# A change to a kernel

A Trainium2 kernel in raw Bass. Each change is traced through the code before it is run; then its result is given, and at the end why.

## The inputs

From the reference program:

~~~python
kernel_name = 'mk_cond_seq_d2_seqx_r4_4821d2'
~~~

The reference program's inputs, by name, type and shape:

~~~text
x: float32 [8, 512, 256]
cond_256: float32 [8, 64]
L0_cond_norm_w: float32 [256, 64]
L0_cond_up_w: float32 [2048, 256]
L0_cond_down_w: float32 [256, 1024]
L1_cond_attn_gamma_w: float32 [256, 64]
L1_cond_attn_beta_w: float32 [256, 64]
L1_cond_W_q: float32 [256, 256]
L1_cond_W_k: float32 [256, 256]
L1_cond_W_v: float32 [256, 256]
L1_cond_W_o: float32 [256, 256]
L1_cond_attn_alpha_w: float32 [256, 64]
L1_cond_ffn_gamma_w: float32 [256, 64]
L1_cond_ffn_beta_w: float32 [256, 64]
L1_cond_gate_w: float32 [1024, 256]
L1_cond_hidden_w: float32 [1024, 256]
L1_cond_out_w: float32 [256, 1024]
L1_cond_out_b: float32 [256]
L1_cond_ffn_alpha_w: float32 [256, 64]
~~~

## The kernel

This version passes the check below. Parts that the changes do not touch are left out, as marked.

~~~python
import concourse.bass as bass
from concourse import mybir
from contextlib import ExitStack
def cond_seq_kernel(nc, x_tok, xT, condT, vec_wT, up_wT, down_wT, wqT, wkT, wvT, woT, gate_wT, hidden_wT,
                    out_wT, out_b, out):
    f32 = mybir.dt.float32
    f32r = mybir.dt.float32r
    bf16 = mybir.dt.bfloat16
    ALU = mybir.AluOpType
    ACT = mybir.ActivationFunctionType
    AX = mybir.AxisListType
    P = 128
    B = condT.shape[1]
    C = condT.shape[0]
    D = vec_wT.shape[2]
    KD = D // P
    S = xT.shape[0] * P // B
# ... lines 18 to 20 left out
    NH = gate_wT.shape[1] // P
    HD = 16
    G = 4
    J = 4
    GP = G // 2
# ... lines 26 to 29 left out
    PARTS = ((0, 0), (0, 1), (1, 0))
    ROWS = 3 * HD
    SROWS = ROWS + 2
    ctx = ExitStack()
    with ctx:
        def sb(stack, name, shape, dt=f32, side="left"):
            return stack.enter_context(nc.sbuf_tensor(name, shape, dt, side=side))
        def sem(name):
            return ctx.enter_context(nc.semaphore(name))
# ... lines 39 to 43 left out
        single = [ctx.enter_context(nc.psum_tensor(f"bank{i}", [P, W], f32)) for i in range(6)]
        raw_pair = ctx.enter_context(nc.psum_tensor("raw_pair", [P, 2, W], f32))
        psum = [s[:] for s in single] + [raw_pair[:, half, :] for half in range(2)]
# ... lines 47 to 51 left out
        gate_w = [sb(ctx, f"gate_w{i}", [P, KD, NH * P], f32r) for i in range(2)]
        hidden_w = [sb(ctx, f"hidden_w{i}", [P, KD, NH * P], f32r) for i in range(2)]
        out_w = [sb(ctx, f"out_w{i}", [P, NH, D], f32r) for i in range(2)]
# ... lines 55 to 76 left out
        rowmax = sb(ctx, "rowmax", [P, J * T])
        shift = sb(ctx, "shift", [P, 2 * J * T], f32r)
        shift_rows = sb(ctx, "shift_rows", [P, 2 * J * T])
# ... lines 80 to 84 left out
        out_st = up_st[:, 1, :].rearrange("p (k n) -> p k n", k=NH)
# ... lines 86 to 106 left out
        late = [(q_st, wq, wqT), (k_st, wk, wkT), (v_st, wv, wvT), (o_st, wo, woT),
                (hidden_st, hidden_w, hidden_wT), (out_st, out_w, out_wT), (gate_st, gate_w, gate_wT)]
        WO = 3
        CHUNKS = [slice(FF, FF + W), slice(0, W), slice(FF + W, FF + 2 * W), slice(W, 2 * W)]
# ... lines 111 to 149 left out
        pair_full = [sem("bank_a_full"), sem("bank_b_full")]
        pair_free = [sem("bank_a_free"), sem("bank_b_free")]
        q_in_high = sem("q_in_high")
        q_in_low = sem("q_in_low")
        f_in_high = sem("f_in_high")
        f_in_copied = sem("f_in_copied")
        f_in_low = sem("f_in_low")
        qk_high = sem("qk_high")
        stacked = [sem(f"stacked{m}") for m in range(2)]
        raw_full = sem("raw_full")
        raw_read = sem("raw_read")
        raw_one_full = sem("raw_one_full")
        raw_one_read = sem("raw_one_read")
        shift_high = sem("shift_high")
# ... lines 164 to 169 stand in the diff
        o_read = sem("o_read")
        norm_steps = sem("norm_steps")
        on_done = sem("on_done")
        on_high = sem("on_high")
        on_low = sem("on_low")
        x2_done = [sem(f"x2_done{m}") for m in range(2)]
        square3_done = sem("square3_done")
# ... lines 177 to 183 left out
        prod_low = sem("prod_low")
# ... lines 185 to 194 left out
        CREDIT2 = {pair_free[0]: 1, pair_free[1]: 1, raw_read: 1, exp_done: 1, pv_done: 2, o_read: 1, on_low: 1,
                   shift_loaded: 1, prod_low: 1, q_in_low: 1, f_in_low: 2,
                   x2_done[0]: 1, x2_done[1]: 1, y_done: 2, y_stored[0]: 1, y_stored[1]: 1}
        def credited(s, value):
            return value + CREDIT1.get(s, CREDIT2.get(s, 0))
# ... lines 200 to 223 left out
        gate_bank = psum[0:2]
        val_bank = psum[2:4]
        down_bank = psum[5]
        xn_bank = psum[4]
# ... lines 228 to 350 left out
        def pe_tile(pe, n):
            def up(j, part, bank, col, free, full):
# ... lines 353 to 356 left out
                steps = [(a, w, k) for k in range(KD) for a, w in PARTS]
                for i, (a, w, k) in enumerate(steps):
                    last = nc.tensor.matmul(bank[j][:], xs_part[a][:, m % 2, k, :],
                                            up_w[w][:, k, col + j * W:col + (j + 1) * W],
                                            start=(i == 0), stop=(i == len(steps) - 1))
# ... lines 362 to 383 left out
        def dve_tile(dve, n):
# ... lines 385 to 392 left out
            def gate(j):
# ... lines 394 to 401 left out
            if live(n, UP):
                gate(0)
# ... lines 404 to 409 left out
            if live(n, UP):
                m = n - UP
                gate(1)
# ... lines 413 to 446 left out
        def load_late_sp(sp, numbers):
            for n in numbers:
                dst, _, src = late[n]
# ... lines 450 to 470 left out
        def late_high_act(act, i):
            n, part = PIECES[i]
            src, dst, _ = late[n]
            act.wait_ge(weight_loaded[n], 2 * J * 16 if n == WO else 16)
            nc.scalar.activation(piece(dst[0], part), piece(src, part), ACT.Copy).then_inc(high_done, 1)
        def late_low_pool(pool, i):
            n, part = PIECES[i]
            src, dst, _ = late[n]
# ... lines 479 to 484 left out
        def xf_of(c):
            return (xa_part, xf_part)[(c + 1) % 2]
# ... lines 487 to 502 left out
        def constants_pool(pool):
            for s, value in list(CREDIT1.items()) + list(CREDIT2.items()):
# ... lines 505 to 511 left out
        def vector_pe(v, k):
            return nc.tensor.matmul(psum[7][:, (v * KD + k) * B:(v * KD + k + 1) * B],
# ... lines 514 to 519 left out
        def vectors_pe(pe):
# ... lines 521 to 526 left out
            for v in range(2):
                last = nc.tensor.matmul(psum[6][0:B, v * D:(v + 1) * D], cond_sb[:], vec_w[:, 5 + v, :],
                                        start=True, stop=True)
            last.then_inc(vectors_done, 1)
        def mean_pe(pe):
            pe.wait_ge(consts_ready, 4)
            pe.wait_ge(down_steps, 1)
            nc.tensor.matmul(psum[5][:, 0:1], ones[:], absum[:], start=True, stop=True).then_inc(mean_summed, 1)
        def vectors_view():
            return psum[7][:, 0:5 * KD * B].rearrange("p (v b) -> p b v", b=B)
# ... lines 537 to 544 left out
        def alphas_dve(dve):
            dve.wait_ge(vectors_done, 3)
            dve.wait_ge(small_loaded, 16 * 2)
            nc.vector.tensor_copy(alpha_sb[:, 0:2, :], psum[6][0:B, :].rearrange("b (a n) -> b a n", a=2)) \
# ... lines 549 to 561 left out
        def down_mean_dve(dve):
            dve.wait_ge(mean_summed, 1)
            nc.vector.tensor_scalar(mean[:], psum[5][:, 0:1], 1.0 / (FF * D), 1e-5, ALU.mult, ALU.max) \
# ... lines 565 to 578 left out
        def phase1_program(eng, tile_step, before):
            for n in range(STEPS):
                before(eng, n)
# ... lines 582 to 587 left out
        HALF_BANK = (psum[3], psum[2])
# ... lines 589 to 592 left out
        def before_sp(sp, n):
            if n == 0:
                load_up_sp(sp, (0,))
            elif n == 1:
                load_up_sp(sp, (1, 2, 3))
            elif n == 2:
                load_down_sp(sp)
                load_late_sp(sp, (0, 1, 2, 3))
            elif n == 3:
                sp.wait_ge(up_low, len(CHUNKS))
                load_late_sp(sp, (4, 5))
            elif n == T + 2:
                sp.wait_ge(down_steps, 6)
                load_late_sp(sp, (6,))
            elif n == 2 * T:
                store_alphas_sp(sp)
            elif n == XA_AT:
# ... lines 610 to 612 left out
            elif n == XA_NEXT_AT:
# ... lines 614 to 617 left out
            elif n >= B * T:
                shift_part_sp(sp, 0, 0, n - B * T)
            elif 0 <= n - STACK_AT < 4:
                sp.wait_ge(stack_ones, 2)
                for w, half, r in STACK_SP[2 * (n - STACK_AT):2 * (n - STACK_AT) + 2]:
                    sp.wait_ge(pair_free[w], credited(pair_free[w], 1))
                    stack_dma(sp, 0, 0, w, half, r)
        def before_act(act, n):
# ... lines 626 to 628 left out
            elif n == 1:
# ... lines 630 to 637 left out
            for w in range(2):
                if n == QK_AT[w] + 1:
                    act.wait_ge(alpha_stored, 16)
                    qk_act(act, 0, w, 0, psum[6 + w])
# ... lines 642 to 656 left out
        def before_pe(pe, n):
            if n == 0:
                scale_pe(pe)
            for w in range(2):
                if n == QK_AT[w]:
                    pe.wait_ge(par_ready, 2)
                    pe.wait_ge(alpha_done, 3)
                    qk_pe(pe, 0, 0, w, 0, psum[6 + w])
# ... lines 665 to 667 left out
        def drain_fill_pe(pe):
            for i in range(DRAIN_FILL):
                nc.tensor.matmul(psum[0][:], wo[0][:, i % GP, 0:P], wo[1][:, 0:2, :].rearrange("p g n -> p (g n)"),
                                 start=(i == 0), stop=(i == DRAIN_FILL - 1))
        def before_dve(dve, n):
# ... lines 673 to 675 left out
            elif n == 1:
                for i in range(1, len(CHUNKS)):
                    up_low_dve(dve, i)
            elif n == STORE:
                vectors_dve(dve)
                alphas_dve(dve)
            for w in range(2):
                if n == QK_AT[w] + 1:
                    qk_dve(dve, 0, w, 0, psum[6 + w])
# ... lines 685 to 690 left out
        hid = [sb(ctx, f"hid{i}", [P, NH, S], f32r) for i in range(2)]
        v_ext = sb(ctx, "v_ext", [P, T, G * J, HD + 1])
        probs = sb(ctx, "probs", [P, 2 * J, S])
# ... lines 694 to 697 left out
        x2 = sb(ctx, "x2", [P, T, D])
        o_sb = sb(ctx, "o_sb", [P, S])
        o_tok = sb(ctx, "o_tok", [P, S])
        o_pair = sb(ctx, "o_pair", [P, S])
        inv_sum = sb(ctx, "inv_sum", [P, S // 32, 1])
        ss3 = sb(ctx, "ss3", [P, T])
        ms3 = sb(ctx, "ms3", [P, T])
# ... lines 705 to 712 stand in the diff
        RAWS = 2 * T
        AHEAD = RAWS + 3
        HALVES = 2 * G * T
        SHIFTS = 8 * 16
        STACK = 12 * 16
        RESERVED = NH - 2
        def staging(m, w, early=False):
            if m == 0 or early:
                return split[:, 2 + w, :], split[:, 6 + w, :]
            return hid[0][:, RESERVED + w, :], hid[1][:, RESERVED + w, :]
        PROJECTION = [(a, m, k) for k in range(KD) for a, m in PARTS]
        def qk_pe(pe, c, m, w, use, bank=None):
            bank = ab[w] if bank is None else bank
            pe.wait_ge(q_in_low, credited(q_in_low, c + 1))
            pe.wait_ge(pair_free[w], credited(pair_free[w], use))
            weight = (wq, wk)[w]
            for i, (a, wp, k) in enumerate(PROJECTION):
                last = nc.tensor.matmul(bank[:], weight[wp][:, k, m * P:(m + 1) * P], xa_of(c)[a][:, k, :],
                                        start=(i == 0), stop=(i == 5))
            last.then_inc(pair_full[w], 1)
        def qk_act(act, m, w, use, bank=None, early=False):
            bank = ab[w] if bank is None else bank
            act.wait_ge(pair_full[w], use + 1)
            nc.scalar.activation(staging(m, w, early)[0], bank[:], ACT.Copy, scale=SOFTMAX_SCALE if w == 0 else 1.0) \
                .then_inc(qk_high, 1)
        def qk_dve(dve, m, w, n, bank=None, early=False):
            bank = ab[w] if bank is None else bank
            dve.wait_ge(qk_high, n + w + 1)
            high, low = staging(m, w, early)
            nc.vector.scalar_tensor_tensor(low, bank[:], SOFTMAX_SCALE if w == 0 else 1.0, high.bitcast(f32),
                                           ALU.mult, ALU.subtract).then_inc(pair_free[w], 1)
        def stacks_of(b, m):
            if (b, m) == (1, 0):
                return hid[0][:, 2:2 + G, :], hid[1][:, 2:2 + G, :]
            return q_stack[:, G * m:G * (m + 1), :], k_stack[:, G * m:G * (m + 1), :]
        def stack_dma(eng, c, m, w, half, r, early=False):
# ... lines 749 to 752 left out
        def stack_sp(sp, c, m, uses, scores=None, all_rows=False, early=False):
            for w in range(2):
                sp.wait_ge(pair_free[w], credited(pair_free[w], uses[w] + 1))
                if scores is not None:
# ... lines 757 to 760 left out
        def stack_act(act, c, m, half, use, scores=None):
            act.wait_ge(pair_free[1], credited(pair_free[1], use + 1))
            if scores is not None:
# ... lines 764 to 766 left out
        def v_pe(pe, c, m, use):
            pe.wait_ge(q_in_low, credited(q_in_low, c + 1))
            pe.wait_ge(pair_free[m], credited(pair_free[m], use))
            for t in range(HALF):
                tok = (m * HALF + t) * P
                for i, (a, wp, k) in enumerate(PROJECTION):
                    last = nc.tensor.matmul(ab[m][:, t * D:(t + 1) * D], xa_of(c)[a][:, k, tok:tok + P],
                                            wv[wp][:, k, :], start=(i == 0), stop=(i == 5))
            last.then_inc(pair_full[m], 1)
        def v_act(act, c, m, use):
            act.wait_ge(pv_done, credited(pv_done, c * 16))
            act.wait_ge(pair_full[m], use + 1)
            nc.scalar.activation(v_ext[:, m * HALF:(m + 1) * HALF, :, 0:HD],
                                 ab[m][:].rearrange("p (t h d) -> p t h d", t=HALF, d=HD), ACT.Copy) \
                .then_inc(pair_free[m], 1)
        AHEAD_FIRST = AHEAD + 1
        LAST_PAUSE = 5
        def raw_of(b, h, ffn):
# ... lines 785 to 789 left out
            return raw_at(b, h + AHEAD_FIRST) if h < HALVES - (AHEAD_FIRST - AHEAD) else None
        def raw_at(b, n):
            return b + n // (RAWS * G), n % (RAWS * G) // RAWS, n % RAWS
        def raw_pe(pe, b, g, e, half):
            slot, qt = 2 * (g % 2) + e // T, e % T
            q_rows, k_rows = stacks_of(b, g // 2)
# ... lines 796 to 799 left out
            rows = slice(64 * half, 64 * half + ROWS)
            mm = nc.tensor.matmul(raw_pair[:, half, :], q_rows[rows, slot, qt * P:(qt + 1) * P],
                                  k_rows[rows, slot, :], start=True, stop=True)
            if half == 0:
                mm.then_inc(raw_full, 1)
        def raw_half_pe(pe, b, g, e, half, n):
            slot, qt = 2 * (g % 2) + e // T, e % T
            q_rows, k_rows = stacks_of(b, g // 2)
            before = b * (RAWS * G) + RAWS * g + e
# ... lines 809 to 812 left out
            else:
                pe.wait_ge(raw_read, credited(raw_read, before))
            rows = slice(64 * half, 64 * half + ROWS)
            nc.tensor.matmul(raw_pair[:, half, :], q_rows[rows, slot, qt * P:(qt + 1) * P],
                             k_rows[rows, slot, :], start=True, stop=True) \
# ... lines 818 to 826 left out
        def shift_dve(dve, b, g):
            n = J * T
# ... lines 829 to 836 left out
        def shift_dma(eng, b, g, part, i):
            row = ROWS + part
            dst = stacks_of(b, g // 2)[0][row:row + 65:64, 2 * (g % 2):2 * (g % 2) + 2, :].rearrange("h s (q i r) -> h s q i r", q=T, r=32)
            first = 32 * i + J * T * part
            eng.dma_start(dst[:, :, :, i, :].bitcast(f32), shift_rows[first:first + J * T, :]) \
# ... lines 842 to 849 left out
                for i in range((P // 32, second)[part]):
                    shift_dma(sp, b, g, part, i)
        def shift_act(act, b, g):
            act.wait_ge(shift_turned, b * G + (g + 1))
            for i in range(P // 64, P // 32):
                shift_dma(act, b, g, 1, i)
        def score_pe(pe, b, g, kt, j):
# ... lines 857 to 874 stand in the diff
                pe.wait_ge(pair_free[m], credited(pair_free[m], v_use[m] + 1))
            pe.wait_ge(exp_done, credited(exp_done, b * 64 + (16 * g + J * (kt + 1))))
            if kt == 0:
                pe.wait_ge(o_read, credited(o_read, b * G + g))
            for j in range(J):
                last = nc.tensor.matmul(o_bank[32 * j:32 * j + HD + 1, :], v_ext[:, kt, J * g + j, :],
                                        probs[:, (kt % 2) * J + j, :], start=(kt == 0), stop=(kt == T - 1))
# ... lines 882 to 903 left out
        def normalise_act(act, b, gp, wo_use=None):
            act.wait_ge(on_done, b * GP + (gp + 1))
            if wo_use is not None:
                act.wait_ge(pair_free[1], credited(pair_free[1], wo_use + 1))
# ... lines 908 to 912 left out
        def bank_view(m):
            return ab[m][:].rearrange("p (t n) -> p t n", t=HALF)
        def halves(tile, m):
            return tile[:, m * HALF:(m + 1) * HALF, :]
        def by_tiles(tile):
            return tile[:].rearrange("p (t n) -> p t n", t=HALF)
        def wo_pe(pe, c, t, use):
            m = t // HALF
            if t == 0:
                pe.wait_ge(on_low, credited(on_low, c * GP + GP))
            if t % HALF == 0:
                pe.wait_ge(pair_free[m], credited(pair_free[m], use))
            steps = [(a, wp, gp) for gp in range(GP) for a, wp in PARTS]
            for i, (a, wp, gp) in enumerate(steps):
                last = nc.tensor.matmul(ab[m][:, (t % HALF) * D:(t % HALF + 1) * D],
                                        split[:, 4 * a + gp, t * P:(t + 1) * P], wo[wp][:, gp, :],
                                        start=(i == 0), stop=(i == len(steps) - 1))
            if t % HALF == HALF - 1:
                last.then_inc(pair_full[m], 1)
        def wo_dve(dve, c, m, use):
            dve.wait_ge(aalpha_loaded, (c + 1) * 16)
            dve.wait_ge(pair_full[m], use + 1)
            dve.wait_ge(y_done, credited(y_done, 2 * c - 1 + m))
            nc.vector.tensor_tensor(by_tiles(scratch[m]), bank_view(m),
                                    aalpha[:].unsqueeze(1).broadcast_to([P, HALF, D]), ALU.mult) \
                .then_inc(pair_free[m], 1)
        def x2_dve(dve, c, m, use, rows=None):
            dve.wait_ge(x1_loaded, (c + 1) * 16)
            if rows is None:
                dve.wait_ge(y_stored[m], credited(y_stored[m], c * 16))
            dve.wait_ge(pair_free[m], credited(pair_free[m], use + 1))
            nc.vector.tensor_tensor(halves(rows or x2, m), halves(x1_in, m), by_tiles(scratch[m]), ALU.add) \
                .then_inc(x2_done[m], 1)
        def squares_act(act, c, m, rows=None, junk=None):
            act.wait_ge(x2_done[m], credited(x2_done[m], c + 1))
            for t in range(m * HALF, (m + 1) * HALF):
                last = nc.scalar.activation((junk or scratch[m])[:, (t % HALF) * D:(t % HALF + 1) * D], (rows or x2)[:, t, :],
# ... lines 950 to 958 left out
        def scaled_wo_pool(pool, step):
            halves_of = [x_in[:, 2 * n:2 * n + 2, :, :].rearrange("p t k n -> p t (k n)") for n in range(2)]
            scale = aalpha[:].unsqueeze(1).broadcast_to([P, GP, D])
            if step < 2:
                pool.wait_ge(aalpha_loaded, B * 16)
                nc.gpsimd.tensor_tensor(halves_of[step], wo[step][:].bitcast(f32), scale, ALU.mult) \
                    .then_inc(alpha_product, 1)
            elif step == 2:
# ... lines 967 to 980 left out
        def normed_dve(dve, c, rows=None, normed=None):
            dve.wait_ge(rstd3_done, c + 1)
            for t in range(HALF):
                last = nc.vector.tensor_scalar((normed or normed_rows)(t), (rows or x2)[:, t, :], rstd3[:, t:t + 1], None, ALU.mult)
            last.then_inc(xn3_done, 1)
        def normed_act(act, c, rows=None, normed=None):
            act.wait_ge(rstd3_done, c + 1)
            for t in range(HALF, T):
                last = nc.scalar.activation((normed or normed_rows)(t), (rows or x2)[:, t, :], ACT.Copy,
                                            scale=rstd3[:, t:t + 1])
            last.then_inc(xn3_done, 1)
        def bias_pool(pool, c, rows=None):
            pool.wait_ge(fbias_loaded, (c + 1) * 16)
            pool.wait_ge(xn3_done, 2 * c + 2)
            rows = rows or x2
            nc.gpsimd.tensor_tensor(rows[:], rows[:], fbias[:].unsqueeze(1).broadcast_to([P, T, D]), ALU.add) \
                .then_inc(x2_biased, 1)
        def xf_pe(pe, c, use, normed=None):
            pe.wait_ge(xn3_done, 2 * c + 2)
            for k in (0, 1) if normed else (1, 0):
                pe.wait_ge(pair_free[k], credited(pair_free[k], use[k]))
                for t in range(T):
                    last = nc.tensor.transpose(ab[k][:, t * P:(t + 1) * P], (normed or normed_rows)(t)[:, k * P:(k + 1) * P],
                                               ident[:])
                last.then_inc(pair_full[k], 1)
        def affine_dve(dve, c):
            nc.vector.tensor_copy(affine[:], par[:, c, FGAM:FGAM + 2 * KD]).then_inc(affine_ready, 1)
        def xf_dve(dve, c, use):
            dve.wait_ge(pair_free[1], credited(pair_free[1], use[1] + 1))
            nc.vector.tensor_copy(xf_of(c)[0][:, 1, :].rearrange("p (t n) -> p t n", t=T), x_in[:, :, 1, :]) \
                .then_inc(f_in_copied, 1)
        def affine_rows_act(act, c, k):
            nc.scalar.activation(x_in[:, :, k, :], ab[k][:].rearrange("p (t n) -> p t n", t=T), ACT.Identity,
                                 bias=affine[:, KD + k:KD + k + 1], scale=affine[:, k:k + 1]).then_inc(pair_free[k], 1)
        def rounded_rows_act(act, c, k):
            nc.scalar.activation(xf_of(c)[0][:, k, :], ab[k][:], ACT.Identity,
                                 bias=affine[:, KD + k:KD + k + 1], scale=affine[:, k:k + 1]) \
                .then_inc((f_in_high, f_in_copied)[k], 1)
        def xf_act(act, c, use, splits):
            act.wait_ge(affine_ready, c + 1)
            act.wait_ge(q_in_low, credited(q_in_low, splits))
            act.wait_ge(pair_full[1], use[1] + 1)
            affine_rows_act(act, c, 1)
            act.wait_ge(pair_full[0], use[0] + 1)
            rounded_rows_act(act, c, 0)
            affine_rows_act(act, c, 0)
        def last_xf_act(act, c, use):
            act.wait_ge(affine_ready, c + 1)
            act.wait_ge(q_in_low, credited(q_in_low, B))
            act.wait_ge(pair_full[0], use[0] + 1)
            rounded_rows_act(act, c, 0)
            affine_rows_act(act, c, 0)
        def xf_pool(pool, c, use, order):
            for k in order:
                pool.wait_ge(pair_free[k], credited(pair_free[k], use[k] + 1))
                if k == 1:
                    pool.wait_ge(f_in_copied, c + 1)
                nc.gpsimd.tensor_tensor(xf_of(c)[1][:, k, :].rearrange("p (t n) -> p t n", t=T), x_in[:, :, k, :],
# ... lines 1039 to 1045 stand in the diff
            pe.wait_ge(f_in_copied, c + 1)
            pe.wait_ge(pair_free[n], credited(pair_free[n], use + (max(f - 1, 0) if spare else f)))
            weight = (gate_w, hidden_w)[n]
            for i, (a, wp, k) in enumerate([(a, wp, k) for a, wp in PARTS for k in order]):
                if n == 0 and f == 0 and a == 1:
                    pe.wait_ge(f_in_low, credited(f_in_low, KD * c + (order.index(k) + 1)))
                last = nc.tensor.matmul(work_bank(n, f, spare)[:], weight[wp][:, k, f * P:(f + 1) * P], xf_of(c)[a][:, k, :],
                                        start=(i == 0), stop=(i == 5))
            last.then_inc(pair_full[n], 1)
        def gate_act(act, c, f, use, spare=False):
            act.wait_ge(pair_full[0], use + (f + 1))
            if f > 0:
                act.wait_ge(pair_free[1], credited(pair_free[1], use + f))
            nc.scalar.activation(scratch[0][:], work_bank(0, f, spare)[:], ACT.Tanh, scale=0.5).then_inc(tanh_done, 1)
        def gate_dve(dve, c, f, spare=False):
            dve.wait_ge(tanh_done, c * NH + (f + 1))
            nc.vector.scalar_tensor_tensor(scratch[0][:], scratch[0][:], 1.0, work_bank(0, f, spare)[:], ALU.add, ALU.mult) \
                .then_inc(pair_free[0], 1)
        def product_dve(dve, c, f, use, spare=False):
            dve.wait_ge(pair_free[0], credited(pair_free[0], use + (f + 1)))
            dve.wait_ge(prod_low, credited(prod_low, c * NH + f))
            dve.wait_ge(pair_full[1], use + (f + 1))
            nc.vector.scalar_tensor_tensor(scratch[1][:], scratch[0][:], 0.5, work_bank(1, f, spare)[:], ALU.mult, ALU.mult) \
                .then_inc(pair_free[1], 1)
        def product_act(act, c, f, use, staged):
            if f == RESERVED:
                act.wait_ge(stacked[1], staged * STACK)
            act.wait_ge(pair_free[1], credited(pair_free[1], use + (f + 1)))
            nc.scalar.activation(hid[0][:, f, :], scratch[1][:], ACT.Copy).then_inc(prod_high, 1)
        def product_pool(pool, c, f):
            pool.wait_ge(prod_high, c * NH + (f + 1))
            nc.gpsimd.tensor_tensor(hid[1][:, f, :], scratch[1][:], hid[0][:, f, :].bitcast(f32), ALU.subtract) \
# ... lines 1078 to 1085 stand in the diff
            for i in range(half * n, half * n + n):
                a, wp, f = steps[i]
                last = nc.tensor.matmul(ab[m][:, (t % HALF) * D:(t % HALF + 1) * D], hid[a][:, f, t * P:(t + 1) * P],
# ... lines 1089 to 1094 stand in the diff
            dve.wait_ge(pair_full[m], use + 1)
            nc.vector.tensor_tensor(by_tiles(scratch[m]), bank_view(m),
                                    fscale[:].unsqueeze(1).broadcast_to([P, HALF, D]), ALU.mult).then_inc(pair_free[m], 1)
        def out_pool(pool, c, m, use):
            pool.wait_ge(x2_biased, c + 1)
            pool.wait_ge(pair_free[m], credited(pair_free[m], use + 1))
# ... lines 1101 to 1107 stand in the diff
        def plan(ffn, following):
            table = [[] for _ in range(HALVES)]
            if ffn:
                table[0] = [("qk", 1, 0), ("qk", 1, 1)]
                for m in range(2):
                    table[V_AT[m]] = [("v", m)]
            else:
                table[0] = [("v", 0)]
                table[3] = [("v", 1)]
            if following:
                for w in range(2):
                    table[(QK0_AT if ffn else QK0_FIRST)[w]] = [("qk", 0, w)]
            if ffn:
                table[WO_AT] = [("wo", 0), ("wo", 1)]
                table[WO_AT + 1] = [("wo", 2), ("wo", 3)]
                table[XF_AT] = [("xf",)]
                for f in range(NH):
# ... lines 1125 to 1136 stand in the diff
                orders = ["qk1", "v", "wo"] + qk0 + ["xf"], ["qk1", "wo", "v", "xf"] + qk0
            else:
                orders = ["v"] + qk0, ["v"] + qk0
            at = {stage: tuple(order.index(stage) for order in orders) for stage in orders[0]}
            n = len(orders[0])
            at["hidden"] = n
            at["out"] = n + NH
            return at, (n + NH + 1 if ffn else n)
# ... lines 1145 to 1150 left out
        def fill_behind_pe(pe, u, at):
            pe.wait_ge(pair_free[1], credited(pair_free[1], u + at["xf"][1] + 1))
            for i in range(FILL):
                nc.tensor.matmul(ab[1][:], wo[0][:, i % GP, 0:P], wo[1][:, 0:2, :].rearrange("p g n -> p (g n)"),
                                 start=(i == 0), stop=(i == FILL - 1))
        def fill_last_pe(pe, h, u, at):
            if h == LAST_FILLS[0]:
                pe.wait_ge(pair_free[0], credited(pair_free[0], u + at["wo"][0] + 1))
            for i in range(LAST_FILL):
                nc.tensor.matmul(ab[0][:], wo[0][:, i % GP, 0:P], wo[1][:, 0:2, :].rearrange("p g n -> p (g n)"),
                                 start=(i == 0), stop=(i == LAST_FILL - 1))
        def fill_pe(pe, h, u, at, count):
            if h == FILL_NEXT:
                pe.wait_ge(pair_free[0], credited(pair_free[0], u + at["qk0"][0] + 1))
            for i in range(count):
                nc.tensor.matmul(ab[0][:], wo[0][:, i % GP, 0:P], wo[1][:, 0:2, :].rearrange("p g n -> p (g n)"),
# ... lines 1167 to 1171 left out
        def excursion_pe(pe, b, h, ffn, following):
            g, kt = h // 2 // T, h // 2 % T
            raws = raw_of(b, h, ffn) is not None
            if raws:
                rb, rg, e = raw_of(b, h, ffn)
            for x in range(2):
                score_pe(pe, b, g, kt, 2 * (h % 2) + x)
                if raws and ffn:
# ... lines 1180 to 1185 stand in the diff
                if not ffn and h == 1:
                    pe.wait_ge(pair_free[1], credited(pair_free[1], 2))
                excursion_pe(pe, b, h, ffn, following)
                if not ffn and h == 2:
                    turn_pe(pe, B * T - 1)
                if not ffn and h == 3:
                    pe.wait_ge(xa_done, credited(xa_done, B * T))
                n = h // 2
                if h % 2 == 0 and (n > 0 or ffn):
                    pb, pg = last_of(b, n // T) if n % T == 0 else (b, n // T)
                    values_pe(pe, pb, pg, (n - 1) % T, both(u, at["v"]) if n in (1, 1 + HALF) else None)
                if not ffn and not table[h] and (h % 2 == 1 and h > 1 or h in LONG_FILLS):
                    fill_pe(pe, h, u, at, LONG_FILLS.get(h, FILL))
                if not following and h == XF_AT + 1:
                    fill_behind_pe(pe, u, at)
                if not following and h in LAST_FILLS:
                    fill_last_pe(pe, h, u, at)
                for p in table[h]:
                    if p[0] == "qk":
                        qk_pe(pe, b if p[1] == 1 else b + 1, p[1], p[2], u + at[f"qk{p[1]}"][p[2]])
                    elif p[0] == "v":
                        v_pe(pe, b, p[1], u + at["v"][p[1]])
                    elif p[0] == "wo":
# ... lines 1209 to 1223 stand in the diff
                    elif p[0] == "qk" and p[1:] != (1, 0):
                        if not ffn and p[2] == 0:
                            act.wait_ge(stacked[1], STACK)
                        qk_act(act, p[1], p[2], u + at[f"qk{p[1]}"][p[2]])
                if ffn and h == V_AT[1] + 1:
                    v_act(act, b, 1, u + at["v"][1])
                for x in range(2):
                    exp_act(act, b, g, kt, 2 * (h % 2) + x)
                if not following and h in (14, 22):
                    shift_act(act, b, h // 8 + 1)
                for p in done:
                    if p[0] == "hidden":
                        product_act(act, b - 1, p[1], u + at["hidden"], b + 1)
                        if not following and p[1] == 3:
# ... lines 1238 to 1251 left out
                if following > 1 and h == SPLIT_NEXT:
# ... lines 1253 to 1258 left out
                if ffn and h == WO_AT + 3:
                    normed_act(act, b - 1)
                if ffn and h == XF_AT:
                    xf_act(act, b - 1, both(u, at["xf"]), b + 2 if following else b + 1)
                if ffn and following and h in (TO_STACK, TO_STACK + 1):
                    stack_act(act, b + 1, 0, h - TO_STACK, u + at["qk0"][1], b * 64 + 32)
        def dve_batch(dve, b, u, ffn, following):
# ... lines 1266 to 1272 stand in the diff
                    elif ffn and p == ("qk", 0, 0):
                        qk_dve(dve, 0, 0, 4 * b + 4)
                    elif p[0] == "wo" and p[1] % HALF == HALF - 1:
                        wo_dve(dve, b - 1, p[1] // HALF, u + at["wo"][p[1] // HALF])
                        if p[1] == T - 1:
                            x2_dve(dve, b - 1, 1, u + at["wo"][1])
                    elif p[0] == "hidden":
                        product_dve(dve, b - 1, p[1], u + at["hidden"])
                    elif p[0] == "out" and p[1] % HALF == HALF - 1 and p[2] == 1:
                        out_dve(dve, b - 1, p[1] // HALF, u + at["out"])
# ... lines 1283 to 1287 left out
                if h < HALVES and raw_of(b, h, ffn) is not None:
# ... lines 1289 to 1303 left out
                for p in done:
                    if p[0] == "gate":
                        gate_dve(dve, b - 1, p[1])
                    elif p == ("qk", 1, 1):
                        qk_dve(dve, 1, 1, 4 * b + 2)
                    elif not ffn and p == ("qk", 0, 0):
                        qk_dve(dve, 0, 0, 4 * b + 4)
                if h < HALVES and h % 8 == 0 and (g > 0 or ffn):
# ... lines 1312 to 1315 left out
                    qk_dve(dve, 1, 0, 4 * b + 2)
                if h == 0 and ffn:
                    turn_dve(dve, b - 1, GP - 1)
                if h % 8 == 1 and g > 0:
                    divide_dve(dve, b, g - 1)
                if h % 8 == 2 and g == 2:
                    turn_dve(dve, b, 0)
        def pool_batch(pool, b, u, ffn, following):
# ... lines 1324 to 1330 stand in the diff
                    normalise_pool(pool, b, 0)
                if following > 1 and h == SPLIT_NEXT:
                    split_xa_pool(pool, b + 2)
                if ffn and h == WO_AT + 3:
                    rstd_pool(pool, b - 1)
                if ffn and h == XF_AT:
                    xf_pool(pool, b - 1, both(u, at["xf"]), (1, 0))
                    bias_pool(pool, b - 1)
                for p in done:
                    if p[0] == "hidden":
                        product_pool(pool, b - 1, p[1])
                        if not following and p[1] < 4:
                            scaled_wo_pool(pool, p[1])
                    elif p[0] == "out" and p[1] % HALF == HALF - 1 and p[2] == 1:
                        out_pool(pool, b - 1, p[1] // HALF, u + at["out"])
# ... lines 1346 to 1353 left out
        def sp_store(sp, c):
            for m in range(2):
                sp.wait_ge(y_done, credited(y_done, 2 * c + (m + 1)))
                sp.dma_start(out[c, m * HALF * P:(m + 1) * HALF * P, :].rearrange("(t p) n -> p t n", p=P),
                             halves(x2, m)).then_inc(y_stored[m], 16)
        def sp_batch(sp, b, u, ffn, following):
            at = uses(ffn, following)[0]
# ... lines 1361 to 1366 left out
            if ffn:
                sp.wait_ge(f_in_low, credited(f_in_low, b * KD))
# ... lines 1369 to 1371 left out
            if following > 1:
# ... lines 1373 to 1377 left out
            if ffn:
                shift_sp(sp, b, 2, P // 32 if following else P // 64)
            if ffn and following:
# ... lines 1381 to 1383 left out
            shift_sp(sp, b, 3, P // 32 if following else P // 64)
            if following:
# ... lines 1386 to 1390 left out
        LAST_BANKS = (psum[2], psum[5], psum[6], psum[7])
# ... lines 1392 to 1408 left out
        def act_before(act):
# ... lines 1410 to 1415 left out
            nc.scalar.activation(exp_junk[:], minus_half[:, 0:1], ACT.Exp)
# ... lines 1417 to 1421 left out
        def act_after(act):
# ... lines 1423 to 1427 left out
            for f in range(NH):
# ... lines 1429 to 1439 left out
        def pool_after(pool):
# ... lines 1441 to 1444 left out
            for f in range(NH):
# ... lines 1446 to 1459 left out
        LAST_WO_BANKS = (psum[6], psum[7], psum[3], psum[1])
        def last_wo_pe(pe, gp, part):
            for t in range(T):
                a, wp = part
                last = nc.tensor.matmul(LAST_WO_BANKS[t][:, 0:D], split[:, 4 * a + gp, t * P:(t + 1) * P], wo[wp][:, gp, :],
                                        start=(gp == 0 and part == PARTS[0]), stop=(gp == GP - 1 and part == PARTS[-1]))
                if gp == GP - 1 and part == PARTS[-1]:
                    last.then_inc(last_wo_full, 1)
        def last_x2_dve(dve, t):
# ... lines 1469 to 1472 left out
            if t % HALF == HALF - 1:
                last.then_inc(x2_done[t // HALF], 1)
        def fill_last(pe, count):
            for i in range(count):
                nc.tensor.matmul(psum[2][:], wo[0][:, i % GP, 0:P], wo[1][:].rearrange("p g n -> p (g n)"),
                                 start=(i == 0), stop=(i == count - 1))
        def last_out_pe(pe, t, half):
            pe.wait_ge(prod_low, credited(prod_low, (B - 1) * NH + NH // 2 * (half + 1)))
            steps = [(a, wp, f) for f in range(NH) for a, wp in PARTS]
            n = len(steps) // 2
            for i in range(half * n, half * n + n):
                a, wp, f = steps[i]
                last = nc.tensor.matmul(LAST_BANKS[t][:, 0:D], hid[a][:, f, t * P:(t + 1) * P], out_w[wp][:, f, :],
                                        start=(i == 0), stop=(i == len(steps) - 1))
            if half == 1:
                last.then_inc(out_full, 1)
        def first_hidden_pe(pe, c):
            pe.wait_ge(f_in_high, c + 1)
            pe.wait_ge(f_in_copied, c + 1)
            for parts in (PARTS[:2], PARTS[2:]):
                if parts == PARTS[2:]:
                    pe.wait_ge(f_in_low, credited(f_in_low, KD * (c + 1)))
                for n, weight in enumerate((gate_w, hidden_w)):
                    for i, (a, wp, k) in enumerate([(a, wp, k) for a, wp in parts for k in range(KD)]):
                        last = nc.tensor.matmul(work_bank(n, 0, True)[:], weight[wp][:, k, 0:P], xf_of(c)[a][:, k, :],
                                                start=(parts == PARTS[:2] and i == 0),
                                                stop=(parts == PARTS[2:] and i == KD - 1))
                    if parts == PARTS[2:]:
                        last.then_inc(pair_full[n], 1)
        def pe_after(pe):
            values_pe(pe, B - 1, G - 1, T - 1)
            pe.wait_ge(raw_read, credited(raw_read, B * RAWS * G))
            pe.wait_ge(pair_free[0], credited(pair_free[0], END))
            pe.wait_ge(scaled_low, 1)
            pe.wait_ge(on_low, credited(on_low, (B - 1) * GP + 1))
            for part in PARTS:
# ... lines 1509 to 1513 left out
            for part in PARTS[:2]:
                last_wo_pe(pe, GP - 1, part)
            pe.wait_ge(on_low, credited(on_low, B * GP))
            last_wo_pe(pe, GP - 1, PARTS[2])
# ... lines 1518 to 1523 left out
            for f in range(1, NH):
                for n in range(2):
                    hidden_pe(pe, B - 1, n, f, END + 1, True)
# ... lines 1527 to 1553 left out
        def last_xf_dve(dve):
            c = B - 1
            dve.wait_ge(affine_ready, c + 1)
            dve.wait_ge(pair_full[1], END + 1)
            scale, bias = affine[:, 1:2], affine[:, KD + 1:KD + 2]
            nc.vector.tensor_scalar(xf_of(c)[0][:, 1, :], ab[1][:], scale, bias, ALU.mult, ALU.add) \
                .then_inc(f_in_copied, 1)
            nc.vector.tensor_scalar(x_in[:, :, 1, :], ab[1][:].rearrange("p (t n) -> p t n", t=T), scale, bias,
                                    ALU.mult, ALU.add).then_inc(pair_free[1], 1)
            dve.wait_ge(pair_free[0], credited(pair_free[0], END + 1))
            nc.vector.tensor_tensor(xf_of(c)[1][:, 0, :].rearrange("p (t n) -> p t n", t=T), x_in[:, :, 0, :],
                                    xf_of(c)[0][:, 0, :].rearrange("p (t n) -> p t n", t=T).bitcast(f32),
                                    ALU.subtract).then_inc(f_in_low, 1)
# ... lines 1567 to 1587 left out
        with nc.Block() as block:
            @block.sync
            def _(sp):
                phase2_program(sp, sp_before, sp_batch, sp_after)
            @block.scalar
            def _(act):
                phase2_program(act, act_before, act_batch, act_after)
            @block.gpsimd
            def _(pool):
                phase2_program(pool, pool_before, pool_batch, pool_after)
            @block.tensor
            def _(pe):
                phase2_program(pe, pe_before, pe_batch, pe_after)
            @block.vector
            def _(dve):
# ... lines 1603 to 1634 left out
~~~

## The check

Each version is built for the chip and then run in the instruction-level simulator with its race detector on. The run must end, and the outputs must be finite and agree with the reference within bounds. A version can fail by a data race, a semaphore race, a deadlock, NaN or inf, wrong values, a read of memory that it has not written, or a refusal by the build. The simulator fills memory that was never written with NaN and refuses most reads of bytes that still belong to an earlier tile.

## Change 1, to the kernel above

~~~diff
--- before.py
+++ after.py
@@ -164,6 +164,7 @@
         shift_low = sem("shift_low")
         shift_turned = sem("shift_turned")
         shift_loaded = sem("shift_loaded")
+        lower_done = sem("lower_done")
         score_full = sem("score_full")
         exp_done = sem("exp_done")
         pv_done = sem("pv_done")
@@ -705,8 +706,9 @@
         affine = sb(ctx, "affine", [P, 2 * KD])
         rstd3 = sb(ctx, "rstd3", [P, T])
         scratch = [sb(ctx, f"scratch{i}", [P, W]) for i in range(2)]
-        score_bank = psum[0:3]
+        score_bank = psum[0:2]
         ab = psum[3:5]
+        turn_bank = (psum[2], psum[3], psum[4])
         o_bank = psum[5]
         SOFTMAX_SCALE = HD ** -0.5
         HALF = T // 2
@@ -857,18 +859,18 @@
             half, slot = j % 2, 2 * (g % 2) + j // 2
             q_rows, k_rows = stacks_of(b, g // 2)
             c = 16 * g + J * kt + j
-            pe.wait_ge(exp_done, credited(exp_done, b * 64 + (c - 2 if c >= 3 else 0)))
+            pe.wait_ge(exp_done, credited(exp_done, max(b * 64 + c - 1, 0)))
             if kt == 0 and j == 0:
                 pe.wait_ge(shift_loaded, credited(shift_loaded, (b * G + (g + 1)) * SHIFTS))
             rows = slice(64 * half, 64 * half + SROWS)
-            nc.tensor.matmul(score_bank[c % 3][:], k_rows[rows, slot, kt * P:(kt + 1) * P], q_rows[rows, slot, :],
+            nc.tensor.matmul(score_bank[c % 2][:], k_rows[rows, slot, kt * P:(kt + 1) * P], q_rows[rows, slot, :],
                              start=True, stop=True).then_inc(score_full, 1)
         def exp_act(act, b, g, kt, j):
             if j == 0:
                 act.wait_ge(pv_done, credited(pv_done, b * 16 + (4 * g + kt - 1)))
             c = 16 * g + J * kt + j
             act.wait_ge(score_full, b * 64 + (c + 1))
-            nc.scalar.activation(probs[:, (kt % 2) * J + j, :], score_bank[c % 3][:], ACT.Exp).then_inc(exp_done, 1)
+            nc.scalar.activation(probs[:, (kt % 2) * J + j, :], score_bank[c % 2][:], ACT.Exp).then_inc(exp_done, 1)
         def values_pe(pe, b, g, kt, v_use=None):
             if v_use is not None:
                 m = kt // HALF
@@ -1039,7 +1041,40 @@
                                         xf_of(c)[0][:, k, :].rearrange("p (t n) -> p t n", t=T).bitcast(f32),
                                         ALU.subtract).then_inc(f_in_low, 1)
         def work_bank(n, f, spare):
-            return psum[n] if spare and f % 2 == 0 else ab[n]
+            if spare:
+                return psum[n] if f % 2 == 0 else ab[n]
+            return turn_bank[(2 * f + n) % 3]
+        LOWER, UPPER = slice(0, 64), slice(64, 128)
+        def hidden_free_pe(pe, c, n, f, use):
+            if n == 0 and f > 1:
+                pe.wait_ge(pair_free[1], credited(pair_free[1], use + f - 1))
+            elif n == 0 and f == 1:
+                pe.wait_ge(pair_free[1], credited(pair_free[1], use))
+            elif n == 1:
+                pe.wait_ge(pair_free[0], credited(pair_free[0], use + f))
+        def hidden_lower_pe(pe, c, n, f, use):
+            hidden_free_pe(pe, c, n, f, use)
+            if n == 0 and f == 0:
+                pe.wait_ge(f_in_high, c + 1)
+                pe.wait_ge(f_in_copied, c + 1)
+            weight = (gate_w, hidden_w)[n]
+            for i, (a, wp, k) in enumerate([(a, wp, k) for a, wp in PARTS for k in (1, 0)]):
+                if n == 0 and f == 0 and a == 1:
+                    pe.wait_ge(f_in_low, credited(f_in_low, KD * c + (2 - k)))
+                last = nc.tensor.matmul(work_bank(n, f, False)[:], weight[wp][LOWER, k, f * P:(f + 1) * P],
+                                        xf_of(c)[a][LOWER, k, :], start=(i == 0), stop=False)
+                if i == 5:
+                    last.then_inc(lower_done, 1)
+                yield
+        def hidden_upper_pe(pe, c, n, f, use, lowers):
+            pe.wait_ge(lower_done, lowers)
+            weight = (gate_w, hidden_w)[n]
+            for i, (a, wp, k) in enumerate([(a, wp, k) for a, wp in PARTS for k in (1, 0)]):
+                last = nc.tensor.matmul(work_bank(n, f, False)[:], weight[wp][UPPER, k, f * P:(f + 1) * P],
+                                        xf_of(c)[a][UPPER, k, :], start=False, stop=(i == 5))
+                if i == 5:
+                    last.then_inc(pair_full[n], 1)
+                yield
         def hidden_pe(pe, c, n, f, use, spare=False):
             order = (0, 1) if spare else (1, 0)
             pe.wait_ge(f_in_high, c + 1)
@@ -1078,8 +1113,7 @@
                 .then_inc(prod_low, 1)
         def out_pe(pe, c, t, half, use):
             m = t // HALF
-            if half == 0 and t % HALF == 0:
-                pe.wait_ge(pair_free[m], credited(pair_free[m], use))
+            out_free_pe(pe, t, half, use - NH)
             pe.wait_ge(prod_low, credited(prod_low, c * NH + NH // 2 * (half + 1)))
             steps = [(a, wp, f) for f in range(NH) for a, wp in PARTS]
             n = len(steps) // 2
@@ -1089,6 +1123,45 @@
                                         out_w[wp][:, f, :], start=(i == 0), stop=(i == len(steps) - 1))
             if t % HALF == HALF - 1 and half == 1:
                 last.then_inc(pair_full[m], 1)
+        def out_steps(half):
+            steps = [(a, wp, f) for f in range(NH) for a, wp in PARTS]
+            n = len(steps) // 2
+            return list(enumerate(steps))[half * n:half * n + n]
+        def out_half_pe(c, t, i, step, rows):
+            a, wp, f = step
+            return nc.tensor.matmul(ab[t // HALF][:, (t % HALF) * D:(t % HALF + 1) * D],
+                                    hid[a][rows, f, t * P:(t + 1) * P], out_w[wp][rows, f, :],
+                                    start=(rows == LOWER and i == 0), stop=(rows == UPPER and i == len(PARTS) * NH - 1))
+        def out_free_pe(pe, t, half, hidden_use):
+            if half == 0 and t == 0:
+                pe.wait_ge(pair_free[1], credited(pair_free[1], hidden_use + NH - 1))
+            elif half == 0 and t == HALF:
+                pe.wait_ge(pair_free[0], credited(pair_free[0], hidden_use + NH))
+        def out_lower_pe(pe, c, t, half, hidden_use):
+            out_free_pe(pe, t, half, hidden_use)
+            pe.wait_ge(prod_low, credited(prod_low, c * NH + NH // 2 * (half + 1)))
+            for n, (i, step) in enumerate(out_steps(half)):
+                last = out_half_pe(c, t, i, step, LOWER)
+                if n == len(out_steps(half)) - 1:
+                    last.then_inc(lower_done, 1)
+                if n % 2 == 1:
+                    yield
+        def out_upper_pe(pe, c, t, half, lowers):
+            pe.wait_ge(lower_done, lowers)
+            for n, (i, step) in enumerate(out_steps(half)):
+                last = out_half_pe(c, t, i, step, UPPER)
+                if half == 1 and t % HALF == HALF - 1 and n == len(out_steps(half)) - 1:
+                    last.then_inc(pair_full[t // HALF], 1)
+                if n % 2 == 1:
+                    yield
+        def beside_pe(lower, upper):
+            for _ in range(6):
+                for half in (lower, upper):
+                    if half is not None:
+                        next(half)
+            for half in (lower, upper):
+                if half is not None:
+                    next(half, None)
         def out_dve(dve, c, m, use):
             dve.wait_ge(fscale_loaded, (c + 1) * 16)
             dve.wait_ge(prod_low, credited(prod_low, c * NH + NH))
@@ -1101,7 +1174,7 @@
             nc.gpsimd.tensor_tensor(halves(x2, m), halves(x2, m), by_tiles(scratch[m]), ALU.add).then_inc(y_done, 1)
         WO_AT = 2
         QK0_FIRST, QK0_AT, V_AT, TO_STACK = (5, 7), (5, 7), (1, 4), 16
-        OUT_PIECES = ([(0, 0)], [(2, 0)], [(0, 1)], [(1, 0)], [(1, 1)], [(2, 1)], [(3, 0)], [(3, 1)])
+        OUT_PIECES = ((0, 0), (2, 0), (0, 1), (2, 1), (1, 0), (3, 0), (1, 1), (3, 1))
         LAST_PIECES = ((0, 0), (0, 1), (1, 0), (1, 1), (2, 0), (2, 1), (3, 0), (3, 1))
         LAST_OUT_AT = (25, 27, 29, 31)
         XF_AT, FFN_AT, OUT_AT, SPLIT_NEXT = 6, 8, 24, 25
@@ -1125,12 +1198,18 @@
                     table[FFN_AT + 2 * f] = [("gate", f)]
                     table[FFN_AT + 2 * f + 1] = [("hidden", f)]
                 if following:
-                    for n, pieces in enumerate(OUT_PIECES):
-                        table[OUT_AT + n] = [("out", t, half) for t, half in pieces]
+                    for n, (t, half) in enumerate(OUT_PIECES):
+                        table[OUT_AT + n] = [("out", t, half)]
                 else:
                     for h, (t, half) in zip(LAST_OUT_AT, LAST_PIECES):
                         table[h] = [("out", t, half)]
             return table
+        LOWERS = 2 * NH + len(OUT_PIECES)
+        def finished(table, following, h):
+            before = table[h - 1] if h > 0 else []
+            skewed = ("gate", "hidden", "out") if following else ("gate", "hidden")
+            done = [p for p in (table[h - 2] if h > 1 else []) if p[0] in skewed]
+            return done + [p for p in before if p[0] not in skewed or h == HALVES]
         def uses(ffn, following):
             qk0 = ["qk0"] * (following > 0)
             if ffn:
@@ -1180,6 +1259,16 @@
                     raw_pe(pe, rb, rg, e, 1 - x)
                 elif raws:
                     raw_half_pe(pe, rb, rg, e, 1 - x, h)
+        def lower_pe(pe, b, p, u, at):
+            if p[0] == "out":
+                return out_lower_pe(pe, b - 1, p[1], p[2], u + at["hidden"])
+            return hidden_lower_pe(pe, b - 1, 0 if p[0] == "gate" else 1, p[1], u + at["hidden"])
+        def upper_pe(pe, b, p, u, at):
+            if p[0] == "out":
+                lowers = LOWERS * (b - 1) + 2 * NH + OUT_PIECES.index(p[1:]) + 1
+                return out_upper_pe(pe, b - 1, p[1], p[2], lowers)
+            n = 0 if p[0] == "gate" else 1
+            return hidden_upper_pe(pe, b - 1, n, p[1], u + at["hidden"], LOWERS * (b - 1) + 2 * p[1] + n + 1)
         def pe_batch(pe, b, u, ffn, following):
             table, at = plan(ffn, following), uses(ffn, following)[0]
             for h in range(HALVES):
@@ -1209,15 +1298,18 @@
                         wo_pe(pe, b - 1, p[1], u + at["wo"][p[1] // HALF])
                     elif p[0] == "xf":
                         xf_pe(pe, b - 1, both(u, at["xf"]))
-                    elif p[0] == "out":
+                    elif p[0] == "out" and not following:
                         out_pe(pe, b - 1, p[1], p[2], u + at["out"])
                     else:
-                        hidden_pe(pe, b - 1, 0 if p[0] == "gate" else 1, p[1], u + at["hidden"])
+                        lower = lower_pe(pe, b, p, u, at)
+                        beside_pe(lower, None if h == FFN_AT else upper_pe(pe, b, table[h - 1][0], u, at))
+                if ffn and h == (HALVES - 1 if following else OUT_AT):
+                    beside_pe(None, upper_pe(pe, b, table[h if following else h - 1][0], u, at))
         def act_batch(act, b, u, ffn, following):
             table, at = plan(ffn, following), uses(ffn, following)[0]
             for h in range(HALVES):
                 g, kt = h // 2 // T, h // 2 % T
-                done = table[h - 1] if h > 0 else []
+                done = finished(table, following, h)
                 for p in done:
                     if p[0] == "gate":
                         gate_act(act, b - 1, p[1], u + at["hidden"])
@@ -1266,7 +1358,7 @@
             table, at = plan(ffn, following), uses(ffn, following)[0]
             for h in range(HALVES + 1):
                 g = h // 2 // T
-                done = table[h - 1] if h > 0 else []
+                done = finished(table, following, h)
                 for p in done:
                     if p == ("qk", 0, 1):
                         qk_dve(dve, 0, 1, 4 * b + 4)
@@ -1324,7 +1416,7 @@
             table, at = plan(ffn, following), uses(ffn, following)[0]
             for h in range(HALVES + 1):
                 g = h // 2 // T
-                done = table[h - 1] if h > 0 else []
+                done = finished(table, following, h)
                 if ffn and h == 1:
                     normalise_pool(pool, b - 1, GP - 1)
                 if g == 2 and h % 8 == 4:
~~~

### Trace

1. The diff, hunk by hunk.
- Semaphore `lower_done` is added.
- `score_bank` shrinks to psum[0:2]. `turn_bank` = psum[2], psum[3], psum[4]. `ab` stays psum[3:5].
- Scores and exps use `c % 2`, and the `exp_done` wait changes.
- `work_bank` without spare rotates over `turn_bank`. The hidden products split into K=64 LOWER and UPPER generators.
- `out_pe` takes its free wait from `out_free_pe`. Split out generators and `beside_pe` are added.
- `OUT_PIECES` is reordered. `LOWERS` and `finished` are added.
- `pe_batch` pairs the lower half of one step with the upper half of the previous one. ACT, DVE and Pool take `done` from `finished`.

2. Score reuse. Score c overwrites bank c%2, last read by exp c-2, so c-1 exps of the batch must be done. The wait is `max(b * 64 + c - 1, 0)`. For b=0, c=0,1 it gives 0; c=2 gives 1; c=63 gives 62. For b=1, c=0 it gives 63, which covers exp 62 of batch 0. The credit of 1 is added as before. Excursion h needs exps only up to 2h-1, which ACT issues at h-1. This closes.

3. Sizes. `OUT_AT` 24 minus `FFN_AT` 8 is two slots per f, so NH=8; RESERVED=6. Step s=2f+n uses `turn_bank[s % 3]`: gate 0 psum[2], hidden 0 psum[3], gate 1 psum[4], hidden 1 psum[2], ..., hidden 6 (s=13) psum[3], gate 7 (14) psum[4], hidden 7 (15) psum[2]. The lower half of s and the upper half of s-1 are always in different banks.

4. Bank reuse in the rotation. The previous user of s is s-3.
- Gate f follows hidden f-2, freed by `product_dve` f-2 at pair_free[1] = use+f-1. The code waits exactly that for f>1. That product needs the upper half issued in slot 2f-2, two slots earlier, so there is no cycle.
- Hidden f follows gate f-1, freed at pair_free[0] = use+f, which is waited.
- With a batch following, gate 1 and hidden 0 take psum[4] and psum[3] from qk0 and xf, and wait for pair_free ≥ use. `use` is n prior uses, qk0 included.

5. Gate 0 has no pair_free wait. Is psum[2] free? Its previous reader is `product_dve` 7 of the preceding batch, and second-half out pieces waited for `prod_low` of all 8, which follows that product. In b=1 the earlier users come before the batches; the old score c=2 used this bank at the start of batch 0 with no real exp wait, and PE now reaches it far later. Could `gate_dve` 0 increment pair_free[0] unordered with `affine_rows_act`? `gate_act` stands behind it on ACT's FIFO and `gate_dve` waits `tanh_done`. Ordered.

6. Input waits. For a==1, `KD * c + (2 - k)` gives 1 for k=1 and 2 for k=0, equal to the old `order.index(k) + 1`. The upper half waits for the complete lower half, so it inherits these.

7. Generators. Hidden yields 6 times. Out has 24 steps, 12 per half, yielding every 2: six. `beside_pe` runs six then closes both. The sixth `next` emits the increment. At h=8 the upper is None; at h=24 with `following` the upper is `table[23][0]`, hidden 7. The last upper half is issued after h=31, or at h=24 when nothing follows. All 16 hidden steps and 8 pieces get both halves.

8. `lower_done`: LOWERS = 24 per batch with `following`. For b=1 gate 0 waits 1, hidden 7 waits 16, pieces 17 to 24; b=2 starts at 25. The last batch has only 16 lowers but nothing is counted after it. At each upper half's first wait, the next lower half's first matmul is issued, but its increment is on its last. The wanted lower half was issued one slot earlier. No deadlock and no ambiguous value.

9. Accumulation. Lower sets start at i==0 and never stop; upper never sets start. In out, pieces alternate psum[3], psum[4]: (0,0),(2,0),(0,1),(2,1),(1,0),(3,0),(1,1),(3,1). The Trainium skill's PSUM page says a start matmul clears the bits over the whole bank. (1,0) starts at h=28, while the upper half of (0,1) was issued at h=27. (3,0) starts at h=29, after the upper half of (2,1) at h=28. Each first tile's group is closed in issue order, so no bits of an open group are lost.

10. Row tiles. The same page warns that TensorE writes from different row tiles into one bank at the same time collide. Lower to upper of one step is guarded by `lower_done`. Upper to the next lower in one bank, for example upper (2,0) at h=26 then lower (2,1) at h=27, has no semaphore. Does something stand between? The excursion at h=27 issues the j-odd score on rows 64 to 113, the upper tile, after that upper half. The tensor engine page states that matmuls start and end in program order, so the lower one cannot start before that score starts behind the upper half. At even h a full-row `values_pe` stands between too. `score_full`, incremented by scores of alternating row tiles and waited on exactly, already relies on this in-order completion. What remains is whether the checker demands a semaphore; no printed line settles it.

11. Out banks. (0,0) takes psum[3] from hidden 6: wait pair_free[1] ≥ use+7. (2,0) takes psum[4] from gate 7: pair_free[0] ≥ use+8. Both exact. With nothing following, `out_pe` passes use-NH, giving the same numbers.

12. `finished`. Gate f is seen at FFN_AT+2f+2, its upper half having been issued at +1. Hidden 7 is seen at h=25. Pieces (1,1) and (3,1) are both seen at h=32, in that order, since DVE and Pool loop to HALVES. qk, wo and xf stay at h-1. No entry is lost or doubled: with nothing following, out is not skewed while table[23] still comes at 25.

13. Skew against other work. Pool at h=25 now issues `split_xa_pool` before `product_pool` 7. A cycle? ACT reaches its split after `product_act` 7, which needs `product_dve` 7, which waits for only 7 `prod_low`, from f≤6. So ACT does not need Pool's product 7. The body of the split is left out, but its buffer, xf_of(b-1), is overwritten by ACT only after the last hidden product was evacuated. Next batch's qk waits on `out_dve` at DVE h=32, whose upper halves are already issued. `product_act` of f=2..5 into the hid stacks of (1,0) only moves later.

14. After the batches, psum[2] (`fill_last`, `LAST_BANKS`) was last read by `product_dve` 7, before the `out_dve` that pair_free[0] ≥ END covers. psum[0] and psum[1] are free once `values_pe` has waited for all exps. K=64 operands at partitions 0 and 64 are legal starts, as raw uses rows from 64.

15. Weighing. No certain fault was found. The riskiest new access is the lower half written into an out bank whose previous upper half has no semaphore; in-order matmuls with an upper-tile score between close it. The remainder is a checker stricter about row tiles, or a left-out line in the splits. The forecast is a pass.

Verdict before the run: it passes the check (chance of passing: 75 in 100).

### Result

The version failed with a data race.

~~~text
PsumBankConflict: PSUM bank conflict (core 0): PE WRITE(bank3) and the earlier PE WRITE(bank3) both use PSUM bank 3, partitions 0-31, and nothing orders them: the earlier instruction is PE instruction #1875 and engine PE is only synchronized with PE instructions through #1851. PSUM collision: two Tensor Engine matmuls from different row tiles (stationary operands at SBUF partitions 64 and 0, tiling mode 64x128) write the same PSUM bank quadrant (partitions 0-127 and 0-127) without ordering. The PE array runs different row tiles of one tiling mode concurrently; on trn2 this is NRT error 1004 (PSUM_COLLISION) at 4 or more fp32 columns per matmul and silently wrong sums at 1-2 columns.
Prior Instruction I-6890 :  PE Matmult out=[dt.float32@bank3_set:[[512, 128], [1, 256]]] in=[dt.float32r@out_w0_set+131840:[[2048, 64], [1, 256]], dt.float32r@hid1_set+263680:[[4096, 64], [1, 128]]] start_tensor_calc=False stop_tensor_calc=False tile_size=(64, 128) tile_position=(64, 0) 
Current Instruction I-6905 :  PE Matmult wait:S[prod_low]>=9 out=[dt.float32@bank3_set:[[512, 128], [1, 256]]] in=[dt.float32r@out_w0_set+1024:[[2048, 64], [1, 256]], dt.float32r@hid0_set+2048:[[4096, 64], [1, 128]]] start_tensor_calc=False stop_tensor_calc=False tile_size=(64, 128) tile_position=(0, 0) 
~~~

## Trying a fix

Step 10 found this pair of accesses. Bank 3, the `hid1` read at rows 64 and `prod_low` 9 make it upper (0,0), #1875, then lower (0,1). Only #1851 is synchronized. Each out piece from the third on needs a semaphore from the upper half two pieces earlier.

~~~diff
--- before.py
+++ after.py
@@ -166,4 +166,5 @@
         shift_loaded = sem("shift_loaded")
         lower_done = sem("lower_done")
+        upper_done = sem("upper_done")
         score_full = sem("score_full")
         exp_done = sem("exp_done")
@@ -1140,4 +1141,7 @@
         def out_lower_pe(pe, c, t, half, hidden_use):
             out_free_pe(pe, t, half, hidden_use)
+            piece = OUT_PIECES.index((t, half))
+            if piece >= 2:
+                pe.wait_ge(upper_done, (len(OUT_PIECES) - 2) * c + piece - 1)
             pe.wait_ge(prod_low, credited(prod_low, c * NH + NH // 2 * (half + 1)))
             for n, (i, step) in enumerate(out_steps(half)):
@@ -1151,6 +1155,9 @@
             for n, (i, step) in enumerate(out_steps(half)):
                 last = out_half_pe(c, t, i, step, UPPER)
-                if half == 1 and t % HALF == HALF - 1 and n == len(out_steps(half)) - 1:
-                    last.then_inc(pair_full[t // HALF], 1)
+                if n == len(out_steps(half)) - 1:
+                    if half == 1 and t % HALF == HALF - 1:
+                        last.then_inc(pair_full[t // HALF], 1)
+                    else:
+                        last.then_inc(upper_done, 1)
                 if n % 2 == 1:
                     yield
~~~

The first six upper out halves raise `upper_done`; the last two keep `pair_full`. Piece i, counted from 0, waits for 6c+i-1, which upper i-2 supplied one slot earlier, so nothing deadlocks, and upper i-1 increments only after that wait. Hidden steps already wait through `pair_free`. The new risks are one more semaphore and a later fault in the skewed out evacuation, which this run had not reached. A pass is likely. Chance of passing: 84 in 100.

The patched version passed the check.

The run confirms that the added waits supply the missing order; the patched version was not run on a chip. They cure the fault and give up only the freedom to start a lower half before that upper half ends. Three wordings need correction. "Step 10 found this pair of accesses": it found the kind of pair, and its example was upper (2,0) before lower (2,1), in bank 4. "Only #1851 is synchronized": the message says through #1851. "Hidden steps already wait through `pair_free`": gate 0 does not. From the second batch with hidden steps on, its order comes through `prod_low`; in the first, the earlier writes to `psum[2]` come before the batches, in code much of which is left out.

## Why change 1 failed

The deciding rule is in the Trainium skill's PSUM page and in the message: two TensorE writes from different row tiles of one tiling mode to one bank quadrant need synchronisation by software. `lower_done` orders lower before upper, never upper before the next lower. Before change 1 the out matmuls used all 128 rows, so no such pair existed.

Chip harm is unclear: K=128 `values_pe` matmuls lie between the named pair, and the tensor engine page measures MATMUL starts and ends in program order.

The trace in hindsight. Step 10 failed. It found the kind of pair and stated that it "has no semaphore", then closed it with "matmuls start and end in program order" and an intervening score, and left open whether the checker demands a semaphore: "no printed line settles it". The PSUM page that it had just cited settles the duty: software must synchronise different row tiles in one bank. Start and end order does not exclude overlap, and the tensor engine page shows row tiles starting about 4 ns apart. The `score_full` precedent does not fit: in `score_pe` both the bank, `c % 2`, and the row tile, `j % 2`, follow the parity of j, so each score bank sees one row tile and same-bank order is never tested. The conditional increment in `out_upper_pe` showed that six of eight upper halves signalled nothing. Step 15 repeated the closure and, although it kept "a checker stricter about row tiles" as a remainder, forecast a pass. Step 9 was right about accumulation bits, but issue order there says nothing on collisions.

To carry over. When matmuls from different row tiles of one tiling mode write one PSUM bank and quadrant, whether or not they accumulate, look at every change of row tile, in both directions, for an order made by a wait, directly or through another engine, or by an explicit drain. Intervening matmuls in other banks are not that wait.
